# A change to a kernel

A Trainium2 kernel in raw Bass. Each change is traced through the code before it is run; then its result is given, and at the end why.

## The inputs

From the reference program:

~~~python
kernel_name = 'mk_seq_preln_d2_jaxref_r4_d2b7ec'
~~~

The reference program's inputs, by name, type and shape:

~~~text
L0_attn_x: float32 [4, 1024, 256]
L0_attn_wq_c: float32 [256]
L0_attn_wq_b: float32 [256]
L0_attn_wk_c: float32 [256]
L0_attn_wk_b: float32 [256]
L0_attn_wv_c: float32 [256]
L0_attn_wv_b: float32 [256]
L0_attn_wo_c: float32 [256]
L0_attn_wo_b: float32 [256]
L0_ffn_gate_W: float32 [8, 256]
L0_ffn_W_gate: float32 [8, 1024, 256]
L0_ffn_W_up: float32 [8, 1024, 256]
L0_ffn_W_down: float32 [8, 256, 1024]
L1_attn_w_in: float32 [256, 768]
L1_attn_w_gate: float32 [256, 512]
L1_attn_b_gate: float32 [512]
L1_attn_amplitudes: float32 [16, 21]
L1_attn_sharpness: float32 [16, 21]
L1_attn_offsets: float32 [16, 21]
L1_ffn_weight_fp8: float32 [256, 256]
L1_ffn_bias: float32 [256]
L1_ffn_input_scale: float32 [1]
L1_ffn_weight_scale: float32 [1]
~~~

## The kernel

This version passes the check below. Parts that the changes do not touch are left out, as marked.

~~~python
import numpy as np
from contextlib import ExitStack
from itertools import chain
import concourse.bass as bass
from concourse import mybir
FP32 = mybir.dt.float32
BF16 = mybir.dt.bfloat16
FP32R = mybir.dt.float32r
I32 = mybir.dt.int32
ALU = mybir.AluOpType
ACT = mybir.ActivationFunctionType
AX = mybir.AxisListType
P = 128
B, S, D = 4, 1024, 256
# ... lines 15 to 28 left out
HALF = 512
# ... lines 30 to 37 left out
FP8_MAX = 448.0
LN_EXP = "natural_log_exp_and_others"
SIGMOID = "sigmoid_and_others"
DMA = 16
class Steps:
    def __init__(self, sem):
        self.sem, self.n = sem, 0
    def of(self, instruction):
        instruction.then_inc(self.sem, 1)
        self.n += 1
        return self.n
class Slots:
    def __init__(self, n, order, emptied, base=None):
        self.n, self.order, self.emptied = n, list(order), emptied
        self.at, self.value, count = {}, {}, dict(base or {})
        for i, job in enumerate(self.order):
            count[job[0]] = count.get(job[0], 0) + 1
            self.at[job], self.value[job] = i, count[job[0]]
    def slot(self, job):
        return self.at[job] % self.n
    def wait_empty(self, e, job):
        if self.at[job] >= self.n:
            before = self.order[self.at[job] - self.n]
            e.wait_ge(self.emptied[before[0]], self.value[before])
class Arena:
    def __init__(self, nc):
        self.nc, self.stack = nc, ExitStack()
    def __call__(self, name, shape, dtype=FP32):
        return self.stack.enter_context(self.nc.sbuf_tensor(name, shape, dtype))
    def close(self):
        self.stack.close()
class Machine:
    ENGINES = 5
    def __init__(self, nc, ctx):
        self.nc, self.ctx = nc, ctx
        self.keep = Arena(nc)
        self.psum = ctx.enter_context(nc.psum_tensor("psum", [P, 8 * HALF], FP32))[:, :]
        self.met = self.sem("met")
        self.dve = Steps(self.sem("dve_steps"))
        self.act = Steps(self.sem("act_steps"))
        self.pool = Steps(self.sem("pool_steps"))
        self.meetings = {}
    def sem(self, name):
        return self.ctx.enter_context(self.nc.semaphore(name))
    def wide(self, slot):
        return self.psum[:, slot * S:(slot + 1) * S]
    def meet(self, e, name):
# ... lines 85 to 90 stand in the diff
    return bass.AP(tensor=row.tensor, offset=row.offset, ap=[[0, parts], *[list(x) for x in row.ap]])
def widen(ap, n):
    return bass.AP(tensor=ap.tensor, offset=ap.offset, ap=[*[list(a) for a in ap.ap], [0, n]])
def repeat(ap, n):
    a = [list(x) for x in ap.ap]
    return bass.AP(tensor=ap.tensor, offset=ap.offset, ap=[a[0], [0, n], *a[1:]])
def alternate(*programs):
    running = list(programs)
    while running:
        running = [p for p in running if next(p, running) is not running]
def run(program):
    for _ in program:
        pass
class Constants:
    def __init__(self, m):
        sb = m.keep
        self.m = m
        self.made = m.sem("constants_made")
        m.ident = sb("ident", [P, P])
        m.ones = sb("ones", [P, P])
        m.head_ones = sb("head_ones", [P, P // HD], BF16)
        m.ones16 = sb("ones16", [P, P // HD], BF16)
        m.before, m.zeros = sb("before", [P, P]), sb("zeros", [P, P])
    def pool(self, e):
        m = self.m
        m.pool.of(e.memset(m.ident[:, :], 0.0))
        m.pool.of(e.memset(m.ones[:, :], 1.0))
        m.pool.of(e.memset(m.zeros[:, :], 0.0))
        filled = m.pool.of(e.memset(m.ones16[:, :], 1.0))
        e.wait_ge(m.pool.sem, filled)
        e.affine_select(out=m.ident[:, :], in_=m.ident[:, :], compare_op=ALU.not_equal, fill=1.0, base=0,
                        pattern=[[-1, P]], channel_multiplier=1).then_inc(self.made, 1)
        e.affine_select(out=m.head_ones[:, :], in_=m.ones16[:, :], compare_op=ALU.is_ge, fill=0.0, base=0,
                        pattern=[[-HD, P // HD]], channel_multiplier=1).then_inc(self.made, 1)
        e.wait_ge(self.made, 2)
        e.affine_select(out=m.head_ones[:, :], in_=m.head_ones[:, :], compare_op=ALU.is_ge, fill=0.0,
                        base=HD - 1, pattern=[[HD, P // HD]], channel_multiplier=-1).then_inc(self.made, 1)
        e.affine_select(out=m.before[:, :], in_=m.ones[:, :], compare_op=ALU.is_ge, fill=0.0, base=-1,
                        pattern=[[1, P]], channel_multiplier=-1).then_inc(self.made, 1)
    def wait(self, e):
        e.wait_ge(self.made, 4)
class ProjectSignals:
    def __init__(self, m):
        sem = m.sem
        self.w_in, self.w_high, self.w_low = sem("p_w_in"), sem("p_w_high"), sem("p_w_low")
        self.x_in = [sem(f"p_x_in{i}") for i in range(Project.X)]
        self.x2_out = [sem(f"p_x2_out{i}") for i in range(Project.X)]
        self.part_out = [sem(f"p_part_out{i}") for i in range(2)]
        self.v_ones = sem("p_v_ones")
        self.combined, self.moments = sem("p_combined"), sem("p_moments")
# ... lines 141 to 146 left out
class Project:
    HALVES, T, W, X = 2 * B, BT // 2, S // 2, 4
    PRODUCTS = ((0, 0), (1, 0), (0, 1))
    def __init__(self, m, signals, layer, v):
        self.m, self.s, self.layer, self.v = m, signals, layer, v
        self.before = layer * self.HALVES
    def prepare(self, sb, raw, weights, biases, parts, x_dram, combine=None):
        layer, T, W = self.layer, self.T, self.W
        n = f"L{layer}_"
# ... lines 156 to 158 left out
        if biases is not None:
# ... lines 160 to 179 left out
        self.ring = Slots(3, order, {"turn": self.s.x_low, "qk": self.s.low, "v": self.s.v_out},
                          {"turn": self.before, "qk": 2 * self.before, "v": self.before})
        self.norms = self.m.psum[:, 6 * HALF:8 * HALF].rearrange("p (n o h) -> p n o h", o=2, h=H)
# ... lines 183 to 207 left out
            if kept and n == 0:
                self.keep_x2(e, n + 2)
            for k in range(n + self.X + (n > 0 or 2 * self.layer), min(n + self.X + 2, self.HALVES)):
                self.fetch(e, k)
            yield n
    def wait_stored(self, e):
        for op in range(2):
            e.wait_ge(self.s.part_out[op], PARTS * DMA * self.half(self.HALVES))
        if self.layer:
            for s in range(self.X):
                e.wait_ge(self.s.x2_out[s], DMA * self.HALVES // self.X)
    def store(self, e, n, op, part):
        e.wait_ge((self.s.high, self.s.low)[part], self.unit(n, op) + 1)
        e.dma_start(self.parts[op, part, n // 2, :, :, n % 2 * self.W:(n % 2 + 1) * self.W],
                    self.split[part][:, op, :, :]).then_inc(self.s.part_out[op], DMA)
    def fetch(self, e, n):
        if self.layer:
            self.fetch_y(e, n)
        if n >= self.X or not self.layer:
            self.fetch_x(e, n)
    def fetch_y(self, e, n):
        s = n % self.X
        if n >= self.X:
            e.wait_ge(self.s.combined, n - self.X + 1)
        for k in range(2):
            e.dma_start(self.rows[k][:, s, :, :], self.y_src[k, n, :, :, :]).then_inc(self.s.x_in[s], DMA)
    def fetch_x(self, e, n):
        s, use = n % self.X, n // self.X
        if use:
            e.wait_ge(self.s.normed, self.T * (self.half(n) - self.X + 1))
        if use and self.layer:
            e.wait_ge(self.s.x2_out[s], DMA * use)
        e.dma_start(self.x[:, s, :, :], self.src[n, :, :, :]).then_inc(self.s.x_in[s], DMA)
    def fetch_ahead(self, e):
        for n in range(self.X):
            self.fetch_x(e, n)
    def load_weights(self, e):
        for i in range(3):
            e.dma_start(self.raw[:, i, :, :],
                        self.weights[i].rearrange("(c p) n -> p c n", p=P)).then_inc(self.s.w_in, DMA)
    def wait_x(self, e, n):
        uses = self.HALVES // self.X
        e.wait_ge(self.s.x_in[n % self.X], DMA * (self.layer * uses + (1 + 2 * self.layer) * (n // self.X + 1)))
    def keep_x2(self, e, n):
        e.wait_ge(self.s.combined, n + 1)
        e.dma_start(self.x2_dst[n, :, :, :], self.x[:, n % self.X, :, :]).then_inc(self.s.x2_out[n % self.X], DMA)
# ... lines 254 to 260 stand in the diff
                self.norm_pe(e, n - 1, 1)
            self.qk_pe(e, n, 1)
            if n + 1 < self.HALVES:
                self.turn_pe(e, n + 1)
            self.norm_pe(e, n, 0)
            tiles = self.v_pe(e, n)
            if n + 1 < self.HALVES:
                run(tiles)
        next(tiles)
        next(tiles)
        self.norm_pe(e, n, 1)
        return tiles
    def turn_pe(self, e, n):
        ps = self.m.wide(self.ring.slot(("turn", n)))
        self.ring.wait_empty(e, ("turn", n))
        for t in range(self.T):
            e.wait_ge(self.s.normed, self.T * self.half(n) + t + 1)
            for c in range(DC):
                tr = e.transpose(ps[:, c * self.W + t * P:c * self.W + (t + 1) * P],
                                 self.xn[:, n % 2, t, c * P:(c + 1) * P], self.m.ident[:, :])
        tr.then_inc(self.s.turned, 1)
    def qk_pe(self, e, n, op):
        job = ("qk", n, op)
        ps = self.m.wide(self.ring.slot(job))
        self.ring.wait_empty(e, job)
        e.wait_ge(self.s.w_low, 3 * self.layer + op + 1)
        e.wait_ge(self.s.x_low, self.half(n) + 1)
        last = (DC - 1, self.PRODUCTS[-1])
        for c in range(DC):
            for k in range(DC):
                for i, j in self.PRODUCTS:
                    mm = e.matmul(ps[:, c * self.W:(c + 1) * self.W],
                                  self.w[:, op, i, k, c * P:(c + 1) * P].bitcast(FP32R),
                                  self.xT[:, n % 2, j, k, :].bitcast(FP32R), start=(k, i, j) == (0, 0, 0),
                                  stop=(k, (i, j)) == last)
        mm.then_inc(self.s.qk_full, 1)
    def v_pe(self, e, n):
        ps = self.m.wide(self.ring.slot(("v", n)))
        self.ring.wait_empty(e, ("v", n))
        e.wait_ge(self.s.w_low, 3 * self.layer + 3)
        last = (DC - 1, self.PRODUCTS[-1])
        for t in range(self.T):
            for k in range(DC):
                for i, j in self.PRODUCTS:
                    mm = e.matmul(ps[:, t * D:(t + 1) * D], self.xT[:, n % 2, j, k, t * P:(t + 1) * P].bitcast(FP32R),
                                  self.w[:, 2, i, k, :].bitcast(FP32R), start=(k, i, j) == (0, 0, 0),
                                  stop=(k, (i, j)) == last)
# ... lines 308 to 318 left out
    def act(self, e):
        if not self.layer:
            self.load_weights(e)
        if self.biases is not None:
# ... lines 323 to 351 left out
    def turn_act(self, e, n):
        ps = self.m.wide(self.ring.slot(("turn", n)))
# ... lines 354 to 356 left out
        e.activation(self.xT[:, n % 2, 0, :, :].bitcast(FP32R), self.chunks(ps), ACT.Copy).then_inc(self.s.x_high, 1)
    def chunks(self, ps):
        return ps.rearrange("p (c w) -> p c w", c=DC)
    def high_act(self, e, n, op):
        ps, high = self.chunks(self.m.wide(self.ring.slot(("qk", n, op)))), self.split[0][:, op, :, :]
# ... lines 362 to 364 left out
        if self.biases is None:
            moved = e.activation(high.bitcast(FP32R), ps, ACT.Copy)
        else:
            for c in range(DC):
                moved = e.activation(high[:, c, :].bitcast(FP32R), ps[:, c, :], ACT.Identity,
# ... lines 370 to 378 left out
    def v_act(self, e, n):
        ps = self.m.wide(self.ring.slot(("v", n)))
        e.wait_ge(self.s.v_full, self.half(n) + 1)
        e.activation(self.v_of(n)[:, :, :, 0:HD], ps.rearrange("p (t h w) -> p t h w", h=H, w=HD),
                     ACT.Copy).then_inc(self.s.v_out, 1)
    def dve(self, e):
        pieces = chain(*(self.normalise(e, n) for n in range(self.HALVES)))
        def prepare(k):
            for _ in range(k):
# ... lines 388 to 408 left out
    def normalise(self, e, n):
        steps, x = self.m.dve, self.x[:, n % self.X, :, :]
        self.wait_x(e, n)
        for k in range(2):
            if self.layer:
# ... lines 414 to 420 left out
                if k:
                    added.then_inc(self.s.combined, 1)
                    e.wait_ge(self.s.combined, n + 1)
# ... lines 424 to 441 left out
    def turn_dve(self, e, n):
        ps = self.chunks(self.m.wide(self.ring.slot(("turn", n))))
        e.wait_ge(self.s.x_high, self.half(n) + 1)
        e.tensor_tensor(self.xT[:, n % 2, 1, :, :].bitcast(FP32R), ps, self.xT[:, n % 2, 0, :, :],
                        ALU.subtract).then_inc(self.s.x_low, 1)
    def low_dve(self, e, n, op):
        ps = self.chunks(self.m.wide(self.ring.slot(("qk", n, op))))
        high, low = (self.split[i][:, op, :, :] for i in range(2))
        e.wait_ge(self.s.high, self.unit(n, op) + 1)
        if self.biases is None:
            split = e.tensor_tensor(low.bitcast(FP32R), ps, high, ALU.subtract)
        else:
            for c in range(DC):
                split = e.scalar_tensor_tensor(out=low[:, c, :].bitcast(FP32R), in0=ps[:, c, :],
                                               scalar=self.b_qk[:, op, c:c + 1], in1=high[:, c, :], op0=ALU.add,
                                               op1=ALU.subtract)
        split.then_inc(self.s.low, 1)
    def v_dve(self, e, n):
        ps = self.m.wide(self.ring.slot(("v", n)))
        e.wait_ge(self.s.v_full, self.half(n) + 1)
        self.wait_weights(e)
        e.tensor_tensor(self.v_of(n)[:, :, :, 0:HD], ps.rearrange("p (t h w) -> p t h w", h=H, w=HD),
                        repeat(self.b_v[:, :].rearrange("p (h w) -> p h w", w=HD), self.T),
                        ALU.add).then_inc(self.s.v_out, 1)
    def norm_max(self, e, j):
        tiles = slice(j * NT // 2, (j + 1) * NT // 2)
        e.wait_ge(self.s.norm_full, self.unit(self.HALVES // 2 * (j + 1), 0))
        return e.reduce_max(self.m.norms[:, j, :], self.norms[:, tiles, :, :].rearrange("p n o h -> p (o h) n"), AX.X)
    def pool(self, e):
        e.memset(self.v[:, :, 0:H * VW].rearrange("p t (h w) -> p t h w", w=VW)[:, :, :, HD:VW],
                 1.0).then_inc(self.s.v_ones, 1)
        e.memset(self.v[:, :, H * VW:], 1.0).then_inc(self.s.v_ones, 1)
        steps = self.m.pool
        a = steps.of(e.memset(self.power[:, :], -0.5))
        e.wait_ge(steps.sem, a)
        for n in range(self.HALVES):
            self.root_pool(e, n)
        e.wait_ge(self.s.v_ones, 2 * (self.layer + 1))
    def root_pool(self, e, n):
        steps, s = self.m.pool, n % 2
        root, offset = self.root[:, s, :], self.offset[:, s, :]
        e.wait_ge(self.s.moments, self.half(n) + 1)
        if n >= 2:
            e.wait_ge(self.s.normed, self.T * (self.half(n) - 1))
        a = steps.of(e.tensor_scalar(root, self.mv[:, s, :, 1], LN_EPS, None, ALU.add))
        steps.of(e.tensor_scalar(offset, self.mv[:, s, :, 0], -1.0, None, ALU.mult))
        e.wait_ge(steps.sem, a)
        a = steps.of(e.tensor_tensor(root, root, self.power[:, :], ALU.pow))
        e.wait_ge(steps.sem, a)
        e.tensor_tensor(offset, offset, root, ALU.mult).then_inc(self.s.rooted, 1)
class Bound:
    BANK = 4
    def __init__(self, m):
        sem = m.sem
        self.m = m
        self.by_dve, self.by_pe, self.root = (sem(f"b_{x}") for x in ("by_dve", "by_pe", "root"))
# ... lines 498 to 503 stand in the diff
        e.wait_ge(self.by_pe, 3 * layer + 1)
        a = steps.of(e.reduce_max(s[:, 0:2], self.turned.rearrange("h (o n) -> h o n", o=2), AX.X))
        e.wait_ge(steps.sem, a)
        e.tensor_tensor(s[:, 2:3], s[:, 0:1], s[:, 1:2], ALU.mult).then_inc(self.by_dve, 1)
        if tables is not None:
            tables.range_dve(e, table_range)
        e.wait_ge(self.by_pe, 3 * layer + 2)
        a = steps.of(e.reduce_max(s[0:1, 9:10], self.row, AX.X))
        e.wait_ge(steps.sem, a)
        e.tensor_scalar(s[0:1, 9:10], s[0:1, 9:10], 1e-12, 1e15, ALU.max, ALU.min).then_inc(self.by_dve, 1)
        e.wait_ge(self.root, layer + 1)
        a = steps.of(e.tensor_scalar(s[0:1, 10:11], s[0:1, 10:11], 1.01 * SCORE_SCALE, None, ALU.mult))
        e.wait_ge(steps.sem, a)
        if tables is not None:
            hi = e.tensor_tensor(s[0:1, 11:12], s[0:1, 10:11], table_range[:, 0:1], ALU.add)
            lo = e.tensor_tensor(s[0:1, 12:13], s[0:1, 10:11], table_range[:, 1:2], ALU.add)
        else:
            hi = e.tensor_copy(s[0:1, 11:12], s[0:1, 10:11])
            lo = e.tensor_copy(s[0:1, 12:13], s[0:1, 10:11])
        hi.then_inc(self.by_dve, 1)
        a = steps.of(lo)
        e.wait_ge(self.by_dve, 4 * layer + 4)
        e.wait_ge(steps.sem, a)
        a = steps.of(e.tensor_tensor(s[0:1, 13:14], s[0:1, 11:12], s[0:1, 12:13], ALU.add))
        e.wait_ge(steps.sem, a)
        steps.of(e.tensor_scalar(m.flag[0:1, 0:1], s[0:1, 13:14], FAST_RANGE, None, ALU.is_le))
        e.wait_ge(self.by_pe, 3 * layer + 3)
        steps.of(e.tensor_scalar(m.shift[:, 0:1], self.shift, -1.0 / SCORE_SCALE, None, ALU.mult))
    def pe(self, e, project, tables, beside):
        m, s, layer = self.m, self.m.bound, project.layer
        e.wait_ge(project.s.low, project.unit(project.HALVES - 1, 1) + 1)
        if tables is not None:
            tables.ends_pe(e)
        next(beside)
        e.wait_ge(self.by_dve, 4 * layer + 1)
        for op in range(2):
            for j in range(2):
                tr = e.transpose(self.turned[:, (2 * op + j) * P:(2 * op + j + 1) * P],
                                 m.norms[:, j, op * H:(op + 1) * H], m.ident[:, :])
        tr.then_inc(self.by_pe, 1)
# ... lines 544 to 549 stand in the diff
        s, steps = self.m.bound, self.m.act
        e.wait_ge(self.by_dve, 4 * layer + 3)
        a = steps.of(e.activation(s[0:1, 9:10], s[0:1, 9:10], ACT.Ln))
        e.wait_ge(steps.sem, a)
        e.activation(s[0:1, 10:11], s[0:1, 9:10], ACT.Exp, scale=0.5).then_inc(self.root, 1)
class FirstClose:
    T, UNITS, LAST = BT // 2, 2 * B, 2 * B - 1
    BY_PE = LAST - 1
    SINGLES = 3 * DC
    def __init__(self, m, t, x1_dram, rows_dram, la):
        sem = m.sem
        self.m, self.la = m, la
        self.x_src = t["x"].rearrange("(u t p) d -> u p t d", p=P, t=self.T)
        self.x1_dst = x1_dram.rearrange("(p u t) d -> u p t d", p=P, t=self.T)
        self.rows_dst = rows_dram.rearrange("(p u t) d -> u p t d", p=P, t=self.T)
        self.t = t
        self.w_in, self.x_in, self.x_biased = sem("c_w_in"), [sem(f"c_x_in{i}") for i in range(2)], sem("c_x_biased")
        self.turned, self.wo_full, self.wo_out = sem("c_turned"), sem("c_wo_full"), sem("c_wo_out")
        self.parted = sem("c_parted")
        self.measured, self.rooted, self.normed = sem("c_measured"), sem("c_rooted"), sem("c_normed")
        self.xn_full, self.xn_out = sem("c_xn_full"), sem("c_xn_out")
        self.logit_full, self.logit_out = sem("c_logit_full"), sem("c_logit_out")
        self.x1_out, self.rows_out = sem("c_x1_out"), sem("c_rows_out")
        self.emptied = {"wo": self.wo_out, "xn": self.xn_out, "logit": self.logit_out}
    def allocate(self, sb):
        T = self.T
        self.omT = sb("c_omT", [P, B, DC, S])
        self.wo, self.bo = sb("wo", [P, DC, D]), sb("bo", [P, D])
        self.wo_high, self.wo_low = sb("wo_high", [P, DC, D]), sb("wo_low", [P, DC, D])
        self.gate, self.gate_rows = sb("gate", [P, DC, EXPERTS]), sb("gate_rows", [P, EXPERTS, D])
        self.x, self.xnT = sb("c_x", [P, 2, T, D]), sb("c_xnT", [P, 2, DC, T * P])
        self.stats, self.mv = sb("c_stats", [P, T, 6]), sb("c_mv", [P, 2, T, 2])
        self.root, self.power = sb("c_root", [P, 2, T]), sb("c_power", [P, T])
        self.product = sb("c_product", [P, 2, D])
    def allocate_rows(self, sb):
        self.x1, self.xn1 = (sb(f"c_{name}", [P, 2, self.T, D]) for name in ("x1", "xn1"))
        self.om_high, self.om_low = (sb(f"c_om_{name}", [P, 2, DC, HALF]) for name in ("high", "low"))
    def parts(self, b):
        return [("part", u, c) for u in (2 * b, 2 * b + 1) for c in range(DC) if self.is_parted(u, c)]
    def is_parted(self, u, c):
        return u < self.LAST or c < DC - 1
    def heavy(self, u):
        for t in range(self.T):
            yield [("wo", u, t), ("stats", u, t)]
    def behind(self, u):
        yield [("store_x1", u), ("root", u), *([("fetch", u + 2)] if u + 2 < self.UNITS else [])]
        for t in range(self.T):
# ... lines 597 to 680 left out
    def single(self, e, out, u, t, i):
        singles = list(self.singles(u))
        k, om, w = singles[i]
        if om is self.omT:
# ... lines 685 to 689 left out
    def add(self, e, u, t, z, ps):
# ... lines 691 to 696 left out
        e.tensor_tensor(self.x1[:, s, t:z, :], ps.rearrange("p (t d) -> p t d", d=D), self.x[:, s, t:z, :],
                        ALU.add).then_inc(self.wo_out, z - t)
    def pe(self, e, job, slots):
# ... lines 700 to 702 left out
        ps = self.m.wide(slots.slot(job))
        slots.wait_empty(e, job)
        if kind == "wo":
# ... lines 706 to 708 left out
            for i, _ in enumerate(self.singles(u)):
                mm = self.single(e, ps[:, 0:D], u, t, i)
            mm.then_inc(self.wo_full, 1)
        elif kind == "xn":
            t = job[2]
            e.wait_ge(self.normed, self.T * u + t + 1)
            for c in range(DC):
                tr = e.transpose(ps[:, c * P:(c + 1) * P], self.xn1[:, u % 2, t, c * P:(c + 1) * P],
                                 self.m.ident[:, :])
            tr.then_inc(self.xn_full, 1)
        elif kind == "logit":
            j = job[2]
            e.wait_ge(self.xn_out, self.T * (u - self.BY_PE) + 2 * (j + 1))
            for i in range(2):
                at = (2 * j + i) * P
                for k in range(DC):
                    mm = e.matmul(ps[:, i * EXPERTS:(i + 1) * EXPERTS], self.xnT[:, u % 2, k, at:at + P],
                                  self.gate[:, k, :], start=(k == 0), stop=(k == DC - 1))
            mm.then_inc(self.logit_full, 1)
    def dve(self, e, job, slots):
        kind, u = job[0], job[1]
        s, steps = u % 2, self.m.dve
        if kind == "wo":
            t = job[2]
            self.add(e, u, t, t + 1, self.m.wide(slots.slot(job))[:, 0:D])
# ... lines 734 to 763 left out
    def act(self, e, job, slots):
        kind, u = job[0], job[1]
        if kind == "xn":
            t = job[2]
            e.wait_ge(self.xn_full, self.T * (u - self.BY_PE) + t + 1)
            e.activation(self.xnT[:, u % 2, :, t * P:(t + 1) * P],
                         self.m.wide(slots.slot(job))[:, 0:D].rearrange("p (c n) -> p c n", c=DC),
                         ACT.Copy).then_inc(self.xn_out, 1)
        elif kind == "logit":
# ... lines 773 to 775 left out
            e.activation(self.la[:, n:n + 2, :], self.m.wide(slots.slot(job))[:, 0:2 * EXPERTS].rearrange(
# ... lines 777 to 779 left out
class QueriesKeys:
    DMAS = 2 * len(Q_SLOTS) * PAIR
    def __init__(self, m, layer, parts, made):
        self.m, self.layer, self.made = m, layer, made
        self.src = parts.rearrange("o i b (h d) t -> o i b d h t", d=HD)
        self.loaded = [m.sem(f"qk{layer}_loaded{i}") for i in range(2)]
    def allocate(self, sb, layer):
        self.qa, self.ka = (sb(f"A{layer}_{x}", [P, 2, PAIR, S]) for x in ("qa", "ka"))
    def fill(self, e):
        for side in range(PAIR):
            rows = slice(side * HEAD_ROWS, side * HEAD_ROWS + SLOT_AT)
            for dst, value in ((self.ka, self.m.ones), (self.qa, self.m.zeros)):
# ... lines 792 to 804 left out
        at = side * HEAD_ROWS
        return slice(at, at + SLOT_AT + len(Q_SLOTS) * HD)
class Attention:
# ... lines 808 to 816 left out
    def __init__(self, m, layer, v, qk, tables, omT, order, close=None):
        self.v, self.qk = v, qk
        sem, n = m.sem, f"a{layer}_"
        self.m, self.layer, self.tables, self.omT, self.order, self.close = m, layer, tables, omT, order, close
# ... lines 821 to 824 left out
        if tables is not None:
# ... lines 826 to 830 left out
        self.lag = 2 if tables is None else 3
        self.plan()
    def plan(self):
        if self.tables is None:
            self.plan_first()
            emptied = {"score0": self.exped[0], "score1": self.exped[1], **self.close.emptied}
            self.ring = Slots(3, [w for w in self.work if w[0] in emptied], emptied,
# ... lines 838 to 842 left out
    def buffer(self, w):
        if self.tables is None:
            return self.m.wide(self.ring.slot(w))
        i = int(w[0] == "score1")
        return self.m.wide(i + self.rings[i].slot(w))
    def wait_empty(self, e, w):
        (self.ring if self.tables is None else self.rings[int(w[0] == "score1")]).wait_empty(e, w)
    def plan_first(self):
# ... lines 851 to 865 left out
        for at in range(len(self.order)):
            for half in range(2):
                tiles = self.projected(at, half)
                singles = [("single", *tile, i) for tile in tiles for i in range(close.SINGLES)]
                for kt in range(BT):
# ... lines 871 to 885 left out
                    for _ in range(2 if at == last and kt in (3, 4, 5) else 1):
# ... lines 887 to 918 left out
        for at in range(len(self.order)):
# ... lines 920 to 936 left out
    def allocate(self, sb):
        n = f"A{self.layer}f_"
        self.probs = sb(n + "probs", [P, self.PROBS, S])
        if self.tables is not None:
            self.squares, self.rec = sb(n + "squares", [P, 2, HALF]), sb(n + "rec", [P, 2, HALF // 32])
            self.third = [sb(f"{n}third{i}", [P, self.THIRD_TO - self.THIRD_FROM]) for i in range(2)]
            self.spare = self.third[0][:, 0:HALF]
# ... lines 944 to 959 left out
    def outputs(self, at, half):
        bank = 6 + (2 * at + half) % 2
        return self.m.psum[:, bank * HALF:(bank + 1) * HALF]
    def ahead(self, e):
        self.load(e, 0)
    def sync(self, e):
        self.copy_rows(e)
        if self.tables is not None:
            self.load_third(e, 0)
        for w in self.work:
            if w[0] == "load" and w[1] < len(self.order):
                self.load(e, w[1])
                if self.tables is not None:
# ... lines 973 to 976 left out
            elif self.close is not None:
                self.close.sync(e, w)
    def load(self, e, at):
        if at >= 2:
            e.wait_ge(self.scored, PAIR * self.eighth(at - 1, 0, 0))
        self.qk.load(e, at % 2, *self.order[at])
    def load_tables(self, e, at):
        n, new = self.table_of(at)
        if not new:
            return
        if n >= 2:
            self.wait_table_free(e, 1 + max(k for k in range(at) if self.table_of(k)[0] == n - 2))
        self.load_first(e, at)
        self.load_third(e, at)
        self.load_others(e, at)
    def load_first(self, e, at):
        self.load_pieces(e, at, self.FIRST, self.first_in[self.table_of(at)[0] % 2])
    def load_third(self, e, at):
        n = self.table_of(at)[0] % 2
        self.load_columns(e, at, self.THIRD, 2, self.third[n][:, :], self.THIRD_FROM, self.THIRD_TO, self.third_in)
    def load_others(self, e, at):
        self.load_pieces(e, at, self.OTHERS, self.others_in[self.table_of(at)[0] % 2])
    def load_pieces(self, e, at, pieces, arrived):
        for a, z in pieces:
            for i in range(GH):
                self.load_columns(e, at, i, 2 if i == self.FOURTH else 0,
                                  self.bias[self.table_of(at)[0] % 2][:, i, a:z], a, z, arrived)
    def load_columns(self, e, at, i, which, dst, a, z, arrived):
        row = self.tables[which, self.order[at][0] * GH + i, :]
        e.dma_start(dst, bass.AP(tensor=row.tensor, offset=row.offset + a,
                                 ap=[[1, P], [1, z - a]])).then_inc(arrived, DMA)
    def last_table(self):
        return max(k for k in range(len(self.order)) if self.table_of(k)[1])
    def wait_table_free(self, e, at):
        e.wait_ge(self.biased[1], self.thirds(at, 0, 0))
        e.wait_ge(self.multiplied, self.eighth(at, 0, 0))
    def thirds(self, at, half, kt):
        n = self.eighth(at, half, kt)
        return n - sum(self.by_pool(k // (2 * BT), k // BT % 2, k % BT) for k in range(n))
    def by_pool(self, at, half, kt):
        return (self.tables is not None and (half, kt) in self.BY_POOL and (at > 0 or half > 0)
                and (at, half, kt) != (len(self.order) - 1, 1, BT - 1))
    def wait_first(self, e, n):
        e.wait_ge(self.first_in[n % 2], DMA * GH * len(self.FIRST) * (n // 2 + 1))
    def wait_others(self, e, n):
        e.wait_ge(self.others_in[n % 2], DMA * GH * len(self.OTHERS) * (n // 2 + 1))
# ... lines 1023 to 1032 stand in the diff
            elif w[0] == "single":
                self.single_pe(e, *last, *w[1:])
            elif self.close is not None:
                self.close.pe(e, w, self.ring)
    def wait_scores_read(self, e):
        n = len(self.order) * 2 * BT
        e.wait_ge(self.biased[0], n)
        e.wait_ge(self.exped[1], n)
    def wait_scored(self, e):
        e.wait_ge(self.scored, len(self.order) * 2 * BT * PAIR)
    def single_pe(self, e, at, half, kt, u, t, i):
        first = self.projected(at, half)[0][1]
        if t == first and i == 0:
            e.wait_ge(self.moved[1 - half], at + half)
            self.close.wait_parts(e, u)
        mm = self.close.single(e, self.beside(half, t - first, t - first + 1), u, t, i)
        if i == self.close.SINGLES - 1:
            mm.then_inc(self.close.wo_full, 1)
    def beside(self, half, a, z):
        return self.outputs(0, 1 - half)[:, a * D:z * D]
    def score_pe(self, e, w):
        _, at, half, kt = w
        s, pair = at % 2, int(w[0] == "score1")
        ps = self.buffer(w)
        self.wait_empty(e, w)
        if half == 0 and kt == 0:
            which = 2 if s else pair
            e.wait_ge(self.m.shifted[which], self.SHIFTED[which] * (self.layer + 1))
        if half == 0 and kt == 0 and pair == 0:
            e.wait_ge(self.qk.loaded[s], DMA * self.qk.DMAS * (at // 2 + 1))
        for side in range(PAIR):
            rows = self.qk.rows(side)
            mm = e.matmul(ps[:, side * HALF:(side + 1) * HALF],
                          self.qk.ka[rows, s, pair, kt * P:(kt + 1) * P].bitcast(FP32R),
                          self.qk.qa[rows, s, pair, half * HALF:(half + 1) * HALF].bitcast(FP32R), start=True,
                          stop=True)
        mm.then_inc(self.scored, 1)
    def products_pe(self, e, at, half, kt):
        g, b = self.order[at]
        O = self.outputs(at, half)
        n = self.eighth(at, half, kt)
        e.wait_ge(self.exped[0], n + 1)
        e.wait_ge(self.exped[1] if self.tables is None else self.multiplied, n + 1)
        if kt == 0 and at:
            e.wait_ge(self.moved[half], at)
            if self.tables is None:
                for u, t in self.projected(*divmod(2 * at + half - 1, 2))[-1:]:
# ... lines 1080 to 1089 left out
    def act(self, e):
        self.qk.wait_made(e)
        for row, ones, shift in self.shift_rows(1):
            e.activation(row, ones, ACT.Copy, scale=shift).then_inc(self.m.shifted[1], 1)
        for w in self.work:
            if w[0] == "score0":
                n = self.eighth(*w[1:])
                probs = self.probs_of(n, 0)
                if self.tables is None:
# ... lines 1099 to 1105 left out
            elif w[0] == "score1":
                n = self.eighth(*w[1:])
                if self.tables is None or self.by_pool(*w[1:]):
# ... lines 1109 to 1114 left out
            elif self.close is not None:
                self.close.act(e, w, self.ring)
# ... lines 1117 to 1120 left out
    def shift_rows(self, pair):
        for side in range(PAIR):
            at = side * HEAD_ROWS
            row = self.qk.qa[at:at + 1, 0, pair, :].rearrange("p (n c) -> p n c", c=P).bitcast(FP32R)
            yield row, repeat(self.m.ones[at:at + 1, :], BT), self.m.shift[at:at + 1, 0:1]
# ... lines 1126 to 1132 left out
    def dve(self, e):
        steps = self.m.dve
        self.qk.wait_made(e)
        for row, ones, shift in self.shift_rows(0):
            e.tensor_scalar(row, ones, shift, None, ALU.mult).then_inc(self.m.shifted[0], 1)
        for w in self.work:
            if w[0] == "score0" and self.tables is not None:
# ... lines 1140 to 1150 left out
            elif w[0] == "score1" and self.tables is not None and not self.by_pool(*w[1:]):
# ... lines 1152 to 1168 left out
            elif self.close is not None:
                self.close.dve(e, w, self.ring)
    def turn(self, e, at, half):
# ... lines 1172 to 1176 left out
        e.transpose(self.squares[:, :], self.outputs(at, half)).then_inc(self.moved[half], 1)
# ... lines 1178 to 1189 left out
    def square(self, e, at, half):
# ... lines 1191 to 1196 left out
        a = steps.of(e.transpose(squares, self.outputs(at, half)))
# ... lines 1198 to 1200 left out
    def divide(self, e, at, half):
# ... lines 1202 to 1206 left out
        e.tensor_tensor(self.kept(c, k, g % 2, self.spare).rearrange("p (n d) -> p n d", d=HD),
                        self.squares[:, half, :].rearrange("p (n c) -> p n c", c=32)[:, :, 0:HD],
                        widen(self.rec[:, half, :], HD), ALU.mult).then_inc(self.divided, 1)
    def turn_back(self, e, at, half):
# ... lines 1211 to 1215 left out
        e.transpose(self.half_of(c, k), self.both_kept(c, k, self.spare)).then_inc(self.turned, 1)
# ... lines 1217 to 1220 left out
    def place(self, c, k, spare):
        return self.half_of(1, k) if c == 0 else self.half_of(1, k + 1) if k + 1 < 2 * B else spare
    def kept(self, c, k, odd, spare):
        return self.place(c, k, spare)[:, odd * HALF // 2:(odd + 1) * HALF // 2]
    def both_kept(self, c, k, spare):
        even = self.kept(c, k, 0, spare)
        return bass.AP(tensor=even.tensor, offset=even.offset,
                       ap=[list(even.ap[0]), [HD, HALF // 32], [HALF // 2, 2], [1, HD]])
    def pool(self, e):
        if self.close is not None:
            self.close.pool_begin(e)
        for w in self.work:
            if self.close is not None:
                self.close.pool(e, w)
            elif w[0] == "divide":
                if self.place(self.order[w[1]][0] // 2, 2 * self.order[w[1]][1] + w[2], None) is None:
# ... lines 1237 to 1260 left out
class SlowAttention:
    def __init__(self, m, layer, v, qk, tables, order, fast):
        self.v, self.qk, self.fast = v, qk, fast
        self.m, self.layer, self.tables, self.order = m, layer, tables, order
        self.loaded = qk.loaded[0]
        self.by_pe, self.by_dve, self.by_act = fast.scored, fast.moved[0], fast.exped[0]
        self.TABLES = 2 * GH if tables is not None else 0
        self.DMAS = qk.DMAS + self.TABLES + PARTS * GH
        self.biased = 1 if tables is not None else 0
        self.PE = GH * BT + 1 + GH * BT * 3
        self.DVE = PAIR + GH * BT * (1 + self.biased) + self.biased + 2 + GH * BT * self.biased + 3 + self.biased
        self.ACT = GH * BT
    def allocate(self, sb):
        n = f"A{self.layer}r_"
        self.probs, self.rec = sb(n + "probs", [P, S]), sb(n + "rec", [P, BT * GH])
        if self.tables is None:
            self.divided = sb(n + "divided", [P, S])
        else:
            self.spare = sb(n + "spare", [P, HALF])[:, :]
        self.nm, self.rmp = sb(n + "nm", [P, GH * BT]), sb(n + "rmp", [GH * BT, PARTS, P])
        if self.tables is not None:
# ... lines 1282 to 1285 left out
    def sync(self, e):
        for at, (g, b) in enumerate(self.order):
# ... lines 1288 to 1290 left out
            if self.tables is not None:
# ... lines 1292 to 1304 left out
    def scores(self, e, i, kt, keys_first):
        left, right = (self.qk.ka, self.qk.qa) if keys_first else (self.qk.qa, self.qk.ka)
        rows = self.qk.rows(i % PAIR)
        for j in range(S // HALF):
            mm = e.matmul(self.m.wide(0)[:, j * HALF:(j + 1) * HALF],
# ... lines 1310 to 1312 left out
    def pe(self, e):
        O = self.m.wide(3)
        for at, (g, b) in enumerate(self.order):
            dve, act = self.DVE * at + PAIR, self.ACT * at
            self.wait_loaded(e, at, False)
            for n in range(GH * BT):
                e.wait_ge(self.by_dve, dve + n * (1 + self.biased))
                self.scores(e, n // BT, n % BT, False)
            dve += GH * BT * (1 + self.biased) + self.biased
            e.wait_ge(self.by_dve, dve)
            e.transpose(self.m.psum[0:GH * BT, 0:P], self.nm[:, :], self.m.ident[:, :]).then_inc(self.by_pe, 1)
# ... lines 1324 to 1326 left out
            for kt in range(BT):
                for i in range(GH):
# ... lines 1329 to 1331 left out
                    self.scores(e, i, kt, True)
# ... lines 1333 to 1339 left out
    def dve(self, e):
        ps = self.m.wide(0)
        self.qk.wait_made(e)
        for at, (g, b) in enumerate(self.order):
# ... lines 1344 to 1350 left out
            for k in range(GH * BT):
                i, t = k // BT, k % BT
                e.wait_ge(self.by_pe, pe + k + 1)
                if self.biased:
                    row = self.mirrored[:, i, P * t:P * t + S][:, ::-1]
                    e.scalar_tensor_tensor(out=ps, in0=ps, scalar=SCORE_SCALE, in1=row, op0=ALU.mult,
# ... lines 1357 to 1359 left out
                e.tensor_reduce(out=self.nm[:, k:k + 1], in_=ps, axis=AX.X, op=ALU.max,
# ... lines 1361 to 1368 left out
            turned = self.m.psum[0:GH * BT, 0:P]
# ... lines 1370 to 1375 left out
            if self.biased:
                for k in range(GH * BT):
# ... lines 1378 to 1380 left out
                    e.scalar_tensor_tensor(out=self.probs[:, :], in0=ps, scalar=SCORE_SCALE, in1=row,
# ... lines 1382 to 1386 left out
    def turn(self, e, at, n):
        g, b = self.order[at]
        e.transpose(self.probs[:, :], self.m.wide(3)).then_inc(self.by_dve, 1)
# ... lines 1390 to 1393 left out
        if self.tables is None:
# ... lines 1395 to 1403 left out
        for half in range(2):
            e.tensor_tensor(self.fast.kept(g // 2, 2 * b + half, g % 2, self.spare).rearrange("p (n d) -> p n d", d=HD),
                            squares[:, half * q:(half + 1) * q, 0:HD],
                            widen(self.rec[:, half * q:(half + 1) * q], HD), ALU.mult).then_inc(self.by_dve, 1)
            if g % 2:
                e.wait_ge(self.by_dve, n + 3 + half)
                e.transpose(self.fast.half_of(g // 2, 2 * b + half),
                            self.fast.both_kept(g // 2, 2 * b + half, self.spare)).then_inc(self.fast.turned, 1)
    def act(self, e):
        e.preload_act_table_set(LN_EXP)
        for at in range(len(self.order)):
            pe = self.PE * at + GH * BT + 1
            dve = self.maxima_ready(at)
            for k in range(GH * BT):
# ... lines 1418 to 1420 left out
                else:
                    e.wait_ge(self.by_pe, pe + 3 * k + 1)
                    e.activation(self.probs[:, :], self.m.wide(0), ACT.Exp,
                                 scale=SCORE_SCALE).then_inc(self.by_act, 1)
class SlowClose:
    def __init__(self, close):
# ... lines 1427 to 1431 left out
        self.ring = Slots(3, [j for j in self.jobs if j[0] in close.emptied], close.emptied)
# ... lines 1433 to 1435 left out
    def pe(self, e):
        for j in self.jobs:
            self.close.pe(e, j, self.ring)
    def dve(self, e):
        for j in self.jobs:
            self.close.dve(e, j, self.ring)
    def act(self, e):
        for j in self.jobs:
            self.close.act(e, j, self.ring)
# ... lines 1445 to 1448 left out
class BiasTables:
# ... lines 1450 to 1453 left out
    def __init__(self, m, t, tables):
        sem = m.sem
        self.m, self.t, self.tables = m, t, tables
# ... lines 1457 to 1460 left out
        self.ends_row = m.psum[0:1, HALF:HALF + 2 * H]
# ... lines 1462 to 1521 left out
    def table_act(self, e, i):
        columns = slice(i * self.PIECE, (i + 1) * self.PIECE)
        e.wait_ge(self.summed, i + 1)
        e.activation(self.table[:, columns], self.m.psum[0:H, self.W + i * self.PIECE:self.W + (i + 1) * self.PIECE],
# ... lines 1526 to 1533 left out
    def pe(self, e):
        e.wait_ge(self.signed, 2 * self.GROUPS + 1)
        for i in range(self.PIECES):
            for _ in range(0 if i else 2 * self.GROUPS + 1):
# ... lines 1538 to 1540 left out
            for j in range(self.PIECE // HALF):
                at = i * self.PIECE + j * HALF
                for g in range(self.GROUPS):
                    mm = e.matmul(self.m.psum[0:H, self.W + at:self.W + at + HALF], self.mask[:, g, :],
# ... lines 1545 to 1560 left out
    def ends_pe(self, e):
        e.wait_ge(self.ends_made, 1)
        for k in range(2):
            e.transpose(self.ends_row[:, k * H:(k + 1) * H], self.ends_of[:, k:k + 1],
                        self.m.ident[0:H, 0:H])
# ... lines 1566 to 1572 left out
class Sinkhorn:
    ANEW = 3
    def __init__(self, m, la, pi):
# ... lines 1576 to 1579 left out
        self.ps_t = m.psum[0:EXPERTS, 0:P]
        self.ps_m = m.psum[:, HALF:HALF + EXPERTS]
        self.ps_s, self.ps_l = (m.psum[:, i * HALF:i * HALF + EXPERTS] for i in (2, 3))
# ... lines 1583 to 1592 left out
    def allocate(self, sb):
        E = EXPERTS
# ... lines 1595 to 1598 left out
    def dve(self, e):
# ... lines 1600 to 1614 left out
        e.tensor_scalar(self.dg[:, :], self.m.ident[0:E, 0:E], self.gm[:, 0:1], None,
# ... lines 1616 to 1668 left out
    def pe(self, e, beside):
        e.wait_ge(self.for_pe, 1)
        e.transpose(self.ps_t, self.cm[:, :], self.m.ident[:, :]).then_inc(self.by_pe, 1)
        e.wait_ge(self.for_pe, 2)
        e.matmul(self.ps_m, self.m.ones[0:EXPERTS, :], self.dg[:, :], start=True, stop=True).then_inc(self.by_pe, 1)
        for n in range(SINKHORN_ITERS):
# ... lines 1675 to 1677 left out
            if n and self.goes_on(n):
                e.matmul(self.ps_s, self.m.ones[:, :], self.cs[:, n % 2, :], start=True, stop=True).then_inc(self.by_pe, 1)
            e.matmul(self.ps_l, self.m.ones[:, :], self.cs[:, n % 2, :], start=True, stop=True).then_inc(self.by_pe, 1)
# ... lines 1681 to 1713 left out
class Route:
# ... lines 1715 to 1718 left out
    def __init__(self, m, pi, tokens, places, plan, planned, pi_made, table_summed):
# ... lines 1720 to 1725 left out
        self.counts = m.psum[:, 0:2 * EXPERTS]
        self.rows = m.psum[0:1, HALF:HALF + self.PLAN * MOE_TILES]
        self.T = m.psum[:, 2 * HALF:2 * HALF + 2 * self.TILES]
    def allocate_constants(self, sb):
        E, J = EXPERTS, MOE_TILES
# ... lines 1731 to 1734 left out
        self.spare = sb("r_spare", [P, J])
    def allocate(self, sb):
        E, J, Q = EXPERTS, MOE_TILES, 2 * NT
        self.key, self.top, self.eq = sb("r_key", [P, NT, E]), sb("r_top", [P, NT]), sb("r_eq", [P, NT, E])
        self.pick, self.both = sb("r_pick", [P, 2, NT, E]), sb("r_both", [P, E, NT])
# ... lines 1740 to 1754 left out
    def pool(self, e):
        imprecise = {"allow_small_or_imprecise_dtypes": True}
        steps = self.m.pool
        for out, pattern, base, by_partition in (
# ... lines 1759 to 1761 left out
                (self.column[:, :], [[1, 2 * NT]], 1, 0), (self.spare[:, :], [[P, MOE_TILES]], 2 * N + 1 - self.EMPTY, 1)):
# ... lines 1763 to 1767 left out
    def pe(self, e):
# ... lines 1769 to 1771 left out
        e.matmul(self.counts[:, EXPERTS:2 * EXPERTS], self.m.ones[:, :], totals, start=True,
# ... lines 1773 to 1775 left out
        for i in range(self.PLAN):
            mm = e.matmul(self.rows[:, i * J:(i + 1) * J], self.list[:, i:i + 1], self.m.ident[0:J, 0:J], start=True,
# ... lines 1778 to 1787 left out
    def dve(self, e):
# ... lines 1789 to 1810 left out
        ones, tiles, tiles_i = self.m.ones[:, 0:E], self.tiles[:, :], self.tiles_i[:, :]
# ... lines 1812 to 1815 left out
        a = steps.of(e.tensor_tensor_scan(self.upto[:, :], ones, tiles, 0.0, ALU.mult, ALU.add))
        done(e.tensor_scalar(self.used[:, :], tiles, 0.0, None, ALU.is_gt))
        e.tensor_tensor_scan(self.nth[:, :], ones, self.used[:, :], 0.0, ALU.mult, ALU.add)
# ... lines 1819 to 1864 left out
    def rows_of_queues(self, e):
# ... lines 1866 to 1879 left out
        done(e.scalar_tensor_tensor(out=second, in0=column, scalar=0.0, in1=self.spare[:, :], op0=ALU.is_equal,
# ... lines 1881 to 1890 left out
class Experts:
    def __init__(self, m, tokens, places, plan, weights, rows_dram, y_dram, routed, table_made):
# ... lines 1893 to 1905 left out
        self.GU = m.psum[:, 0:2 * F].rearrange("p (a f) -> p a f", a=2)
        self.HT = m.psum[:, 2 * F:3 * F]
        self.XT = m.psum[:, 3 * F:3 * F + DC * P]
        self.Y = m.psum[:, 3 * F + HALF:3 * F + HALF + D]
# ... lines 1910 to 1978 left out
    def act(self, e):
        def high_part(j, a, b, got, value, flag=None, is_set=True):
            buf = bass.ds(self.planned(e, OTHER_BUFFER, j), 1)
            is_new = self.planned(e, IS_NEW, j if flag is None else flag)
# ... lines 1983 to 2049 left out
    def pe(self, e):
# ... lines 2051 to 2055 left out
        def wait_for_weights(j):
            usual = None if j == 1 else "second" if j == 2 else j - 2
            with e.If(buffer_of(j) != buffer_of(j - 1)):
                if usual is None:
# ... lines 2060 to 2083 left out
        def turn_rows(j):
# ... lines 2085 to 2088 left out
            for c in range(DC):
                tr = e.transpose(self.XT[:, c * P:(c + 1) * P], self.x[:, s, c * P:(c + 1) * P], self.m.ident[:, :])
            tr.then_inc(self.x_turned, 1)
        def turn_hidden(j):
# ... lines 2093 to 2095 left out
            for f in range(FC):
                tr = e.transpose(self.HT[:, f * P:(f + 1) * P], self.hid[:, f * P:(f + 1) * P], self.m.ident[:, :])
# ... lines 2098 to 2122 left out
class SecondClose:
# ... lines 2124 to 2131 left out
    def __init__(self, m, omT, t, x2_dram, out_dram):
# ... lines 2133 to 2144 left out
        self.ring = Slots(4, self.pe_order(), {"gate": self.gated, "xq": self.xq_moved, "out": self.added})
# ... lines 2146 to 2228 left out
    def turn(self, e, job, src, full):
        ps = self.m.wide(self.ring.slot(job))
        self.ring.wait_empty(e, job)
        for c in range(DC):
            for t in range(self.TILES):
                tr = e.transpose(ps[:, c * self.W + t * P:c * self.W + (t + 1) * P], src[:, t, c * P:(c + 1) * P],
                                 self.m.ident[:, :])
        tr.then_inc(full, 1)
    def gate_pe(self, e, job):
        _, u, i = job
        ps = self.m.wide(self.ring.slot(job))
        self.ring.wait_empty(e, job)
        e.wait_ge(self.turned, 2 * B + u + 1 if u == 0 or (u, i) == (1, 0) else 4 * B)
        for j in range(2):
            out, at = ps[:, j * HALF:(j + 1) * HALF], u * self.W + (2 * i + j) * P
            e.matmul(out, self.m.ones[:, :].bitcast(FP32R), self.bias[:, 0:2 * D].bitcast(FP32R), start=True,
# ... lines 2245 to 2249 left out
    def product_pe(self, e, job):
        u = job[1]
        ps = self.m.wide(self.ring.slot(job))
        self.ring.wait_empty(e, job)
        for t in range(self.TILES):
            out = ps[:, t * D:(t + 1) * D]
            e.matmul(out, self.m.ones[:, :].bitcast(FP32R), self.bias[:, 2 * D:3 * D].bitcast(FP32R), start=True,
                     stop=False)
            for k in range(DC):
                for w in (self.w8_high, self.w8_low):
                    mm = e.matmul(out, self.xqT[:, u % 2, k, t * P:(t + 1) * P].bitcast(FP32R),
                                  w[:, k, :].bitcast(FP32R), start=False, stop=(k == DC - 1 and w is self.w8_low))
# ... lines 2262 to 2276 left out
    def pair(self, u, i, part):
        return self.m.wide(self.ring.slot(("gate", u, i))).rearrange("p (t n) -> p t n", t=2)[
# ... lines 2279 to 2298 left out
    def moved_act(self, e, u):
# ... lines 2300 to 2302 left out
        e.activation(self.xqT[:, u % 2, :, :].rearrange("p c n -> p (c n)").bitcast(FP32R),
                     self.m.wide(self.ring.slot(("xq", u))), ACT.Copy).then_inc(self.xq_moved, 1)
# ... lines 2305 to 2321 left out
    def gate_dve(self, e, u, i):
# ... lines 2323 to 2327 left out
        if i == 0:
            for arrived, (a, _) in zip(self.x_in, self.LOADS):
# ... lines 2330 to 2361 left out
    def add_dve(self, e, u):
        e.wait_ge(self.out_full, u + 1)
        x = self.x[:, u, :, :]
        e.tensor_tensor(x, self.m.wide(self.ring.slot(("out", u))).rearrange("p (t d) -> p t d", d=D), x,
# ... lines 2366 to 2393 left out
        tables = scratch("tables", [3, H, 2 * S])
# ... lines 2395 to 2408 left out
        self.qk = [QueriesKeys(m, layer, parts, made) for layer in range(2)]
# ... lines 2410 to 2430 left out
        self.tables = BiasTables(m, t, tables)
# ... lines 2432 to 2497 left out
        for layer in range(2):
# ... lines 2499 to 2526 left out
        for layer in range(2):
# ... lines 2528 to 2563 left out
        for layer in range(2):
# ... lines 2565 to 2600 left out
        for layer in range(2):
# ... lines 2602 to 2638 left out
        for layer in range(2):
# ... lines 2640 to 2742 left out
~~~

## The check

Each version is built for the chip and then run in the instruction-level simulator with its race detector on. The run must end, and the outputs must be finite and agree with the reference within bounds. A version can fail by a data race, a semaphore race, a deadlock, NaN or inf, wrong values, a read of memory that it has not written, or a refusal by the build. The simulator fills memory that was never written with NaN and refuses most reads of bytes that still belong to an earlier tile.

## Change 1, to the kernel above

~~~diff
--- before.py
+++ after.py
@@ -85,6 +85,9 @@
         n = self.meetings[name] = self.meetings.get(name, 0) + 1
         e.drain().then_inc(self.met, 1)
         e.wait_ge(self.met, self.ENGINES * n)
+    def idle_pe(self, e, n, ps):
+        for _ in range(n):
+            e.matmul(ps[:, 0:P], self.ident[:, :], self.ones[:, :], start=True, stop=True)
     def pass_by(self, e):
         e.drain().then_inc(self.met, 1)
 def across(row, parts):
@@ -254,7 +257,13 @@
     def wait_weights(self, e):
         e.wait_ge(self.s.w_in, (9 if self.layer else 6) * DMA)
     def pe(self, e):
+        spare = self.m.wide(self.ring.slot(("qk", 0, 1)))
+        if self.layer:
+            e.wait_ge(self.s.combined, 1)
+            self.m.idle_pe(e, 14, spare)
         self.turn_pe(e, 0)
+        if self.layer:
+            self.m.idle_pe(e, 6, spare)
         for n in range(self.HALVES):
             self.qk_pe(e, n, 0)
             if n:
@@ -498,6 +507,7 @@
         at = self.BANK * HALF
         self.turned, self.row = m.psum[0:H, at:at + 4 * P], m.psum[0:1, at + HALF:at + HALF + H]
         self.shift = m.psum[:, at + HALF + 4 * H:at + HALF + 4 * H + 1]
+        self.spare = m.psum[:, at:at + P]
     def dve(self, e, project, tables, table_range):
         m, s, steps, layer = self.m, self.m.bound, self.m.dve, project.layer
         project.norm_max(e, 1).then_inc(self.by_dve, 1)
@@ -544,6 +554,7 @@
         run(beside)
         e.wait_ge(self.by_dve, 4 * layer + 2)
         e.transpose(self.row, s[:, 2:3], m.ident[0:H, 0:H]).then_inc(self.by_pe, 1)
+        m.idle_pe(e, 6, self.spare)
         e.wait_ge(self.by_dve, 4 * layer + 4)
         e.matmul(self.shift, m.ones[0:1, :], s[0:1, 11:12], start=True, stop=True).then_inc(self.by_pe, 1)
     def act(self, e, layer):
@@ -1023,10 +1034,16 @@
     def bias_of(self, at, half, kt, heads):
         end = P * kt + S - half * HALF
         return self.bias[self.table_of(at)[0] % 2][:, heads, end - HALF:end][:, :, ::-1]
+    IDLE_FIRST, IDLE_NEXT, IDLE_SCORES = 10, 5, 3
     def pe(self, e):
+        scores, spare = 0, self.outputs(0, 1)
+        self.m.idle_pe(e, self.IDLE_FIRST, spare)
         for w in self.work:
             if w[0] in ("score0", "score1"):
                 self.score_pe(e, w)
+                scores += 1
+                if self.tables is not None and scores <= self.IDLE_SCORES:
+                    self.m.idle_pe(e, self.IDLE_NEXT, spare)
             elif w[0] == "pv":
                 self.products_pe(e, *w[1:])
                 last = w[1:]
~~~

### Trace

1. The diff, hunk by hunk.
 - `Machine.idle_pe(e, n, ps)`: n full 128x128 fp32 matmuls of `ident` and `ones` into `ps[:, 0:P]`, start and stop both True, no increment.
 - `Project.pe`: `spare` is the wide slot of `("qk", 0, 1)`. In layer 1 only, there is a wait `combined >= 1`, 14 idle matmuls, `turn_pe(e, 0)`, then 6 more.
 - `Bound.__init__`: `self.spare = m.psum[:, at:at + P]` with BANK 4, so bank 4, columns 0 to 127.
 - `Bound.pe`: 6 idle matmuls between the transpose into `row` and the wait `by_dve >= 4 * layer + 4`.
 - `Attention.pe`: 10 idle matmuls into `outputs(0, 1)` before the work loop. With tables (layer 1), 5 more follow each of the first three score jobs.

2. Operand legality. `ident` and `ones` are `sb(..., [P, P])` at the default FP32, both in SBUF at partition 0. The output is fp32 PSUM, 128 columns = 512 bytes, inside one 2 KiB bank when it starts at a bank boundary. `wide(slot)` starts at slot * 1024 fp32, bank 2 * slot. `spare` of Bound starts at bank 4, and `outputs(0, 1)` at bank 6 + 1 = 7. All are legal. The values are 1.0 times 1.0 plus zeros, so the result is 1.0 everywhere and no NaN arises.

3. Who writes `ident` and `ones` before the reads? Pool fills `ones`, waits on `filled`, then runs the four `affine_select` instructions counted by `made`; `wait` asks for 4. The PE call of that wait is not printed, but the first idle matmul stands in `Bound.pe` of layer 0, after every `turn_pe` of that layer has read `ident`. The last counted select follows the fills and itself reads `ones`. No printed line writes either tensor again.

4. Which slot is `("qk", 0, 1)`? The order list is left out, but PE issues turn 0, qk 0 0, then for n = 0 no norm work, then qk 0 1. Its ring index is 2, slot 2 of 3, banks 4 and 5. Turn 0 is slot 0 (banks 0, 1) and qk 0 0 slot 1 (banks 2, 3). The 6 matmuls after `turn_pe(e, 0)` touch bank 4 only, so ACT and DVE reading the turned data in banks 0 and 1 meet no collision and lose no data.

5. Does an earlier phase still read bank 4 when layer 1 starts its 14? `Experts.HT` begins at `2 * F`, which is bank 4. The idle matmuls wait on `combined >= 1`. DVE gives that increment after `wait_x`, which needs the layer's x and both y fetches of half 0. The y rows come from the experts' final results, which must leave PSUM through an engine copy before any DMA. The fetch's wait on the experts' stores lies in left-out lines. The old first write of bank 4, `qk_pe(0, 1)`, rests on the same chain: `x_low` follows turning, which follows `normed`, which follows `combined`. Its extra wait on `w_low` concerns weights in SBUF. The new write therefore comes earlier in time but after the same link.

6. Is the new wait sound? `combined` is incremented only in `added.then_inc(self.s.combined, 1)` under `if self.layer`, once per half, by DVE alone. It starts at 0 for layer 1; the sync queue uses the same numbering, `n + 1` and `n - self.X + 1`. Value 1 needs half 0's loads and DVE adds, none of which depends on a printed PE step of this layer. `turn_pe(0)` waited on `normed`, which comes later than `combined`, so no cycle is added.

7. Can a start=True in bank 4 break an accumulation? By the Trainium skill's PSUM page, first_mm clears the written bits of the bank over the written quadrants. No group is open in bank 4 at either place in `Project.pe`: qk 0 1 starts its own group later with `start=(k, i, j) == (0, 0, 0)`. PE writes are also in order; the TensorE page states that matmuls start and complete in program order.

8. Bound, bank 4. `turned` is `psum[0:H, at:at + 4 * P]`, the whole bank on H rows, and the idle output overwrites its first 128 columns. Is DVE still reading it? DVE counts: `norm_max(e, 1)` gives by_dve 4L+1. Then `reduce_max(s[:, 0:2], self.turned...)` is a step that DVE waits for, and the product into `s[:, 2:3]` gives 4L+2. PE waits `by_dve >= 4 * layer + 2` before the transpose to `row`, so before the idle matmuls. The read is over, for L = 0 (value 2) and L = 1 (value 6).

9. Bound, neighbouring banks. `row` and `shift` are at `at + HALF` onward, bank 5. DVE's `reduce_max` of `row` can overlap the idle matmuls, but in bank 5 against bank 4; no collision, and clearing bits in bank 4 leaves bank 5 alone. The last shift matmul has its own start=True.

10. Bound, the projection's tail. Ring indices by the PE program: qk n 0 = 1 + 4n, qk n 1 = 2 + 4n, turn n+1 = 3 + 4n, v n = 4 + 4n for n up to 6. For n = 7 they are 29, 30 and v 7 = 31. Then v 7 is slot 1 (banks 2, 3), still being emptied by ACT or DVE perhaps. qk 7 1 is slot 0, and qk 7 0 is slot 2, banks 4 and 5. `Bound.pe` waits for `s.low` at `unit(HALVES - 1, 1) + 1`, the last low part, so slot 2's readers have finished. The bias ends row is in bank 1. Bank 4 is free of others.

11. Attention's first 10, bank 7, with no wait of their own. The last users are the norms in banks 6 and 7. `norm_max(e, 1)` reads the second half of the tiles, and its completion is by_dve 4L+1, which PE has passed. `norm_max` for j = 0 stands earlier on the FIFO DVE queue. Bank 7 has no remaining reader; DVE's read of `shift` is in bank 5.

12. Does bank 7 hold results while idle matmuls run? In layer 0 they run only before the loop, ahead of every product and of `beside(...)`. In layer 1 score jobs 1, 2 and 3 are followed by 5 each; a fourth has scores = 4 and adds none. Outputs for (0, 0) use bank 6, and (0, 1) uses bank 7 only after the eight key tiles of half 0. With `lag = 3` even the first product lies behind these scores. Scores use wides 0 to 2, banks 0 to 5, so DVE and ACT reads of them miss bank 7. Readers of `outputs(0, 1)`, `turn` and `square` among them, come after its products, whose own group start overwrites the ones.

13. Could the added matmuls disturb semaphore counts? `idle_pe` has no `then_inc`; `mm.then_inc(self.scored, 1)` stays on the last real score matmul, and in `turn_pe` it stays on `tr`. No count moves. `SlowAttention` is untouched and has its own `pe`.

14. Weighing. No step leaves a fault. The riskiest new access is the layer 1 write to bank 4 ahead of `turn_pe`, closed by `e.wait_ge(self.s.combined, 1)` and DVE's wait for the y rows. Part of that chain is in left-out lines. Next is the overwrite of `turned`, closed by `e.wait_ge(self.by_dve, 4 * layer + 2)`. The forecast is a pass.

Verdict before the run: it passes the check (chance of passing: 88 in 100).

### Result

The version passed the check. It also gave the right result on a Trainium2 chip.

## Why change 1 passed

A near version failed with a data race:

~~~text
PsumBankConflict: PSUM bank conflict (core 0): DVE READ(psum) and the earlier PE WRITE(psum) both use PSUM bank 5, partitions 0-31, and nothing orders them: the earlier instruction is PE instruction #587 and engine DVE is only synchronized with PE instructions through #581.
Prior Instruction I-759 :  PE Matmult out=[dt.float32@psum_set+2944:[[4096, 128], [1, 128]]] in=[dt.float32@ones_set:[[128, 128], [1, 128]], dt.float32@ident_set:[[128, 128], [1, 128]]] start_tensor_calc=True stop_tensor_calc=True tile_size=(128, 128) tile_position=(0, 0) 
[cut]
~~~

From that version to this one:

~~~diff
--- before.py
+++ after.py
@@ -508,5 +508,5 @@
         self.turned, self.row = m.psum[0:H, at:at + 4 * P], m.psum[0:1, at + HALF:at + HALF + H]
         self.shift = m.psum[:, at + HALF + 4 * H:at + HALF + 4 * H + 1]
-        self.spare = m.psum[:, at + 2 * HALF - P:at + 2 * HALF]
+        self.spare = m.psum[:, at:at + P]
     def dve(self, e, project, tables, table_range):
         m, s, steps, layer = self.m, self.m.bound, self.m.dve, project.layer
~~~

The change could most easily have broken in `Bound.pe`. Six idle matmuls run there straight after the transpose into `self.row`, whose increment makes `by_pe` reach `3 * layer + 2` and releases DVE to run `reduce_max` on `self.row`. That read is in bank 5. Nothing makes that read wait for the idle matmuls, which carry no increment.

`self.spare = m.psum[:, at:at + P]` keeps them in bank 4. The last reader of that bank, `reduce_max` over `self.turned`, has finished before `by_dve` reaches `4 * layer + 2`, and PE waits for that value.

The near version began at 4 * 512 + 1024 - 128 = 2944, the `psum_set+2944` of the message, in bank 5. Its columns were disjoint from `row` and `shift`, but the bank was the same. DVE was synchronized through PE #581 and the conflicting write was #587, six instructions later, which fits the transpose and the six idle matmuls. The printed part of the message does not name the DVE instruction; it is likely the `reduce_max` of `row`, since DVE's read of `shift` waits for `by_pe >= 3 * layer + 3`, which comes after the idle matmuls.

The rule comes from the message and from the Trainium skill's PSUM page: two engines must not be in one bank and 32-partition quadrant at once, whatever the columns, and an order between them must be enforced. This version also gave the right result on the chip.

The trace in hindsight. The forecast was right. Steps 8 and 9 decided it. Step 8 closed the overwrite of `turned` with `by_dve >= 4 * layer + 2`. Step 9 saw that DVE's `reduce_max` of `row` can overlap the idle matmuls and set "bank 5 against bank 4", which is exactly the difference from the near version. Step 14 ranked the layer 1 write to bank 4 as riskiest, while the near run shows the danger beside `row`.

Steps 4 and 10 inferred the ring order, step 5 the experts' stores, step 11 the place of the first `norm_max`, and step 12 the layer 1 rings, all from left-out lines. The pass and the chip result agree with them but do not print those lines.

To carry over. When filler matmuls without an increment are added after a matmul or transpose that releases a reader, check the PSUM bank and quadrant they write against that reader's, since disjoint columns of the same bank do not separate them.
